# Per-group completion semaphores for the stores of h to DRAM and the loads that wait on them

A Trainium2 kernel in raw Bass, reviewed for correctness before it was run.

## The reference

~~~python
import numpy as np
import jax
import jax.numpy as jnp
def _softmax(x, axis=-1):
    return jax.nn.softmax(x, axis=axis)
def _gelu(x):
    return jax.nn.gelu(x, approximate=True)
def _silu(x):
    return jax.nn.silu(x)
def _sigmoid(x):
    return jax.nn.sigmoid(x)
def _layernorm(x, axis=-1, eps=1e-05):
    m = jnp.mean(x, axis=axis, keepdims=True)
    v = jnp.var(x, axis=axis, keepdims=True)
    return (x - m) / jnp.sqrt(v + eps)
def _scatter_add(tgt, idx, src, axis=0):
    return tgt.at[idx].add(src)
def _segment_sum(src, seg, n):
    return jax.ops.segment_sum(src, seg, n)
kernel_name = 'mk_rec_standalone_d1_rec_r8_a6d737'
def setup_inputs(seed: int=0):
    np.random.seed(seed)
    _w = jnp.asarray
    def _rec_inputs():
        import jax
        import jax.numpy as jnp
        _rk = jax.random.key(seed)
        r_x = -0.000112629 + 1.00026 * jax.random.normal(jax.random.fold_in(_rk, 1), (1024, 50, 300), jnp.float32)
        r_label_embedding = -1.64977e-06 + 0.999867 * jax.random.normal(jax.random.fold_in(_rk, 2), (1024, 200, 300), jnp.float32)
        return (r_x, r_label_embedding)
    r_x, r_label_embedding = _rec_inputs()
    def _L0_rec_setup():
        import jax, jax.numpy as jnp
        import numpy as np
        E, U, C, T, N, B, K = (300, 300, 4, 8, 50, 512, 200)
        P = E * (E - 1) // 2
        PAD = jnp.float32(-2 ** 32 + 1)
        def _attn_pool(x, mask, w_a, b_a, w_b):
            score = jnp.exp((x @ w_a + b_a) @ w_b)
            score = jnp.where(mask == 0, PAD, score)
            p = jax.nn.softmax(score, axis=1)
            return jnp.einsum('bne,bn->be', x, p[..., 0])
        key = jax.random.key(seed)
        ks = jax.random.split(key, 20)
        s = 0.02
        return {'x': jax.random.normal(ks[0], (B, N, E), jnp.float32), 'label_embedding': jax.random.normal(ks[1], (B, K, U), jnp.float32), 'w1': jax.random.normal(ks[2], (E, T), jnp.float32) * s, 'b1': jnp.zeros((T,), jnp.float32), 'w2': jax.random.normal(ks[3], (T, 1), jnp.float32) * s, 'w3': jax.random.normal(ks[4], (E, T), jnp.float32) * s, 'b3': jnp.zeros((T,), jnp.float32), 'w4': jax.random.normal(ks[5], (T, 1), jnp.float32) * s, 'w5': jax.random.normal(ks[6], (2 * E, E), jnp.float32) * s, 'b5': jnp.zeros((E,), jnp.float32), 'w6': jax.random.normal(ks[7], (E, E), jnp.float32) * s, 'b6': jnp.zeros((E,), jnp.float32), 'w7': jax.random.normal(ks[8], (P, E), jnp.float32) * s, 'b7': jnp.zeros((E,), jnp.float32), 'w8': jax.random.normal(ks[9], (2 * E, U), jnp.float32) * s, 'b8': jnp.zeros((U,), jnp.float32), 'v': jax.random.uniform(ks[10], (E, C), jnp.float32)}
    _L0_rec_all = _L0_rec_setup()
    _L0_rec_in = {k: v for k, v in _L0_rec_all.items() if k in ('w1', 'b1', 'w2', 'w3', 'b3', 'w4', 'w5', 'b5', 'w6', 'b6', 'w7', 'b7', 'w8', 'b8', 'v')}
    del _L0_rec_all
    return {'r_x': r_x, 'r_label_embedding': r_label_embedding, 'L0_rec_w1': _L0_rec_in['w1'], 'L0_rec_b1': _L0_rec_in['b1'], 'L0_rec_w2': _L0_rec_in['w2'], 'L0_rec_w3': _L0_rec_in['w3'], 'L0_rec_b3': _L0_rec_in['b3'], 'L0_rec_w4': _L0_rec_in['w4'], 'L0_rec_w5': _L0_rec_in['w5'], 'L0_rec_b5': _L0_rec_in['b5'], 'L0_rec_w6': _L0_rec_in['w6'], 'L0_rec_b6': _L0_rec_in['b6'], 'L0_rec_w7': _L0_rec_in['w7'], 'L0_rec_b7': _L0_rec_in['b7'], 'L0_rec_w8': _L0_rec_in['w8'], 'L0_rec_b8': _L0_rec_in['b8'], 'L0_rec_v': _L0_rec_in['v']}
def reference(r_x, r_label_embedding, L0_rec_w1, L0_rec_b1, L0_rec_w2, L0_rec_w3, L0_rec_b3, L0_rec_w4, L0_rec_w5, L0_rec_b5, L0_rec_w6, L0_rec_b6, L0_rec_w7, L0_rec_b7, L0_rec_w8, L0_rec_b8, L0_rec_v):
    import jax
    import jax.numpy as jnp
    def _L0_rec_ref(x, label_embedding, w1, b1, w2, w3, b3, w4, w5, b5, w6, b6, w7, b7, w8, b8, v):
        import jax, jax.numpy as jnp
        import numpy as np
        E, U, C, T, N, B, K = (300, 300, 4, 8, 50, 512, 200)
        P = E * (E - 1) // 2
        PAD = jnp.float32(-2 ** 32 + 1)
        def _attn_pool(x, mask, w_a, b_a, w_b):
            score = jnp.exp((x @ w_a + b_a) @ w_b)
            score = jnp.where(mask == 0, PAD, score)
            p = jax.nn.softmax(score, axis=1)
            return jnp.einsum('bne,bn->be', x, p[..., 0])
        mask = jnp.sign(jnp.sum(jnp.abs(x), axis=2))[..., None]
        q1 = _attn_pool(x, mask, w1, b1, w2)
        q2 = _attn_pool(x, mask, w3, b3, w4)
        h = jnp.concatenate([q1, q2], axis=1) @ w5 + b5
        f6 = h @ w6 + b6
        iu, ju = jnp.triu_indices(E, k=1)
        g = (v @ v.T)[iu, ju]
        cross = h[:, iu] * h[:, ju] * g
        f7 = cross @ w7 + b7
        out8 = jnp.concatenate([f6, f7], axis=1) @ w8 + b8
        return jnp.einsum('bu,bku->bk', out8, label_embedding)
    y = _L0_rec_ref(r_x, r_label_embedding, L0_rec_w1, L0_rec_b1, L0_rec_w2, L0_rec_w3, L0_rec_b3, L0_rec_w4, L0_rec_w5, L0_rec_b5, L0_rec_w6, L0_rec_b6, L0_rec_w7, L0_rec_b7, L0_rec_w8, L0_rec_b8, L0_rec_v)
    return y
_drawn_inputs = setup_inputs
def setup_inputs(seed=0):
    import zlib
    import numpy as np
    out = dict(_drawn_inputs(seed))
    spreads = {'L0_rec_b1': (0.0, 0.8),
     'L0_rec_b3': (0.0, 0.8),
     'L0_rec_b5': (0.0, 0.1),
     'L0_rec_b6': (0.0, 0.1),
     'L0_rec_b7': (0.0, 0.1),
     'L0_rec_b8': (0.0, 0.1)}
    factors = {'L0_rec_w1': 8.0, 'L0_rec_w2': 8.0, 'L0_rec_w3': 8.0, 'L0_rec_w4': 8.0}
    for name, (base, spread) in spreads.items():
        noise = np.random.default_rng([zlib.crc32(name.encode()), seed]).standard_normal(out[name].shape)
        drawn = base * np.exp(spread * noise) if base else spread * noise
        out[name] = jnp.asarray(drawn.astype(out[name].dtype))
    for name, factor in factors.items():
        out[name] = (out[name] * factor).astype(out[name].dtype)
    return out
~~~

## The kernel before

This version failed with a semaphore race:

~~~text
SemaphoreRace: SP (I-229) waits for semaphore $150 h_stored >= 576, which can be met by Pool (I-1124) (incremented it to 304), Pool (I-1125) (incremented it to 320), Pool (I-1126) (incremented it to 336), Pool (I-1127) (incremented it to 352), Pool (I-1128) (incremented it to 368), Pool (I-1129) (incremented it to 384), Pool (I-1130) (incremented it to 400), Pool (I-1131) (incremented it to 416), Pool (I-1132) (incremented it to 432), Pool (I-1133) (incremented it to 448), Pool (I-1134) (incremented it to 464), Pool (I-1135) (incremented it to 480), Pool (I-1136) (incremented it to 496), Pool (I-1137) (incremented it to 512), Pool (I-1138) (incremented it to 528), Pool (I-1139) (incremented it to 544), Pool (I-1140) (incremented it to 560), Pool (I-1141) (incremented it to 576) and also by Pool (I-1143) (incremented it to 592), Pool (I-1144) (incremented it to 608), Pool (I-1145) (incremented it to 624), Pool (I-1146) (incremented it to 640), Pool (I-1147) (incremented it to 656), Pool (I-1148) (incremented it to 672), Pool (I-1149) (incremented it to 688), Pool (I-1150) (incremented it to 704), Pool (I-1151) (incremented it to 720), Pool (I-1152) (incremented it to 736), Pool (I-1153) (incremented it to 752), Pool (I-1154) (incremented it to 768), Pool (I-1155) (incremented it t [cut]
~~~

~~~python
from contextlib import ExitStack
import concourse.bass as bass
import numpy as np
from concourse import mybir
F32 = mybir.dt.float32
U32 = mybir.dt.uint32
BF16 = mybir.dt.bfloat16
ALU = mybir.AluOpType
ACT = mybir.ActivationFunctionType
AX = mybir.AxisListType
P = 128
E = 300
PAD = float(-2 ** 32 + 1)
REST = E - 2 * P
FOLD = 4
QUAD = 4
CUSTOM = (4, 4, 1)
NA, NB, ND = 8, 8, 3
LEFTS = ("A32", "A64", "B32", "B64", "B96", "C")
def unit_table():
    units, buf = [], 0
    for k in range(NA):
        first = 1 if k == 0 else 0
        units.append(("A", buf, first, QUAD - first))
        units.append(("B", buf, 0, QUAD))
        if k == 0:
            units.append(("A32", buf, 0, 1))
        units.append(("A64", buf, first, QUAD - first))
        for left in ("B32", "B64", "B96", "C"):
            units.append((left, buf, 0, QUAD))
        buf += 1
    for k in range(NB):
        first = 1 if k == 0 else 0
        units.append(("B", buf, first, QUAD - first))
        if k == 0:
            units.append(("B32", buf, 0, 1))
        units.append(("B64", buf, first, QUAD - first))
        units.append(("C", buf, 0, QUAD))
        buf += 1
    for k in range(ND):
        units.append(("A", buf, 0, QUAD))
        units.append(("B", buf, 0, QUAD))
        buf += 1
    for n in CUSTOM:
        units.append(("own", buf, 0, n))
        buf += 2
    return units, buf
def tile_rows():
    p = np.arange(P)
    base = {"A": p, "B": P + p, "C": 2 * P + p % 32}
    for name in LEFTS[:-1]:
        base[name] = "AB".index(name[0]) * P + (p + int(name[1:])) % P
    units, _ = unit_table()
    tiles = []
    for left, buf, j0, n in units:
        for j in range(j0, j0 + n):
            if left == "own":
                break
            if buf < NA:
                right = (p + QUAD * buf + j) % P
            elif buf < NA + NB:
                right = P + (p + QUAD * (buf - NA) + j) % P
            else:
                right = 2 * P + 32 + (p + QUAD * (buf - NA - NB) + j) % 12
            tiles.append((base[left], right))
    half = np.concatenate([np.arange(64), P + np.arange(64)])
    tiles.append((half, half + 64))
    for i in range(7):
        q = p % REST
        tiles.append((2 * P + q, 2 * P + (q + 3 * i + 1 + p // REST) % REST))
    left, right = np.full(P, -1), np.full(P, -1)
    for r in range(4):
        for j in range(7):
            left[7 * r + j] = 2 * P + 40 + r
            right[7 * r + j] = 2 * P + (40 + r + 3 * j + 3) % REST
    left[28:50], right[28:50] = 2 * P + np.arange(22), 2 * P + np.arange(22) + 22
    tiles.append((left, right))
    return np.array([t[0] for t in tiles]), np.array([t[1] for t in tiles])
LAST_ROWS = 50
UNITS, BUFS = unit_table()
NU = len(UNITS)
OWN = NA + NB + ND
LAST_USE = [max(k for k, u in enumerate(UNITS) if u[1] == b or u[0] == "own" and u[1] == b - 1) for b in range(BUFS)]
NT = sum(u[3] for u in UNITS)
UNIT_TILE = [sum(u[3] for u in UNITS[:k]) for k in range(NU + 1)]
def rec_kernel(nc, x, label, w13, w24, w5, w6, w8, bcols, b8, w7p, vleft, vright, out):
    B, N, _ = x.shape
    K = label.shape[1]
    HID = w24.shape[0]
    VC = vleft.shape[1] // NT
    CHUNKS = [(c * P, min(P, E - c * P)) for c in range((E + P - 1) // P)]
    NCH = len(CHUNKS)
    NBT = B // P
    GB = 2
    G = NBT // GB
    L = GB * P
    NS = 2 * NBT
    GS = 2 * GB
    UB = P // FOLD
    M = 2 * UB
    PARTS = P // 2 // UB
    T = N // FOLD
    TT = PARTS * T
    CUTS = [(0, T)] if T <= 7 else [(0, 7), (7, T)]
    CHUNK = [(j, t0, t1) for j in range(PARTS) for t0, t1 in CUTS]
    XT = max(t1 - t0 for _, t0, t1 in CHUNK)
    XCH = len(CHUNK)
    XROWS = 2 * TT
    XSLOTS = 9
    HALVES = [GS] + [NS - GS] + [0] * (G - 1)
    FIRST = [sum(HALVES[:k]) for k in range(len(HALVES))]
    ROUNDS = [1 << k for k in range(FOLD.bit_length() - 1)]
    LR = 5
    LC = K // LR
    LSLOTS = 13
    SSLOTS = 2
    CSLOTS = 4
    WSLOTS = 3
    WUNITS = 2
    NWB = (NU + WUNITS - 1) // WUNITS
    AHEAD = 2
    WCOLS = WUNITS * QUAD * E
    HEAD_ROWS = 8
    X_UNTIL = 75
    LABEL_FROM = 11
    ctx = ExitStack()
    with ctx:
        def sb(name, shape, dt=F32):
            return ctx.enter_context(nc.sbuf_tensor(name, shape, dt))
        def sem(name):
            return ctx.enter_context(nc.semaphore(name))
        stream = sb("stream", [P, max(XSLOTS * XT, LSLOTS * LR) * E])
        xring = stream[:, 0:XSLOTS * XT * E].rearrange("p (k t e) -> p k t e", k=XSLOTS, t=XT)
        lring = stream[:, 0:LSLOTS * LR * E].rearrange("p (k r e) -> p k r e", k=LSLOTS, r=LR)
        wring = sb("wring", [P, WSLOTS, WCOLS])
        sring = sb("sring", [P, SSLOTS, QUAD * L])
        cring = sb("cring", [P, CSLOTS, QUAD * L])
        hT = sb("hT", [P, G, NCH, L])
        lefts = sb("lefts", [P, len(LEFTS), L])
        f6T = sb("f6T", [P, NCH, L])
        poolT = sb("poolT", [P, 2, NCH, 2, P // 2])
        flat = sb("flat", [P, 2, E])
        flat7 = sb("flat7", [P, GB, E])
        f7T = sb("f7T", [P, GB, NCH, P])
        wts = sb("wts", [P, TT, 2, UB])
        out8 = sb("out8", [P, 2 * GB, E])
        score = sb("score", [P, GB, K])
        w5sb = sb("w5sb", [P, 2 * NCH, E])
        w6sb = sb("w6sb", [P, NCH, E])
        w8sb = sb("w8sb", [P, 2 * NCH, E])
        ubc = sb("ubc", [P, 2, E + 1])
        onehot = sb("onehot", [P, UB])
        both = sb("both", [P, 2, UB])
        headmask = sb("headmask", [P, 2])
        den = sb("den", [P, 2, 2])
        denjunk = sb("denjunk", [P, 2])
        ident = sb("ident", [P, P])
        ones = sb("ones", [1, P])
        brow = sb("brow", [1, E])
        bcol = sb("bcol", [P, 3, NCH])
        gcol = sb("gcol", [P, NT])
        small = sb("small", [P, 3, 2, 3 * TT + 3 * PARTS])
        junk = sb("junk", [P, 2, 2, E], BF16)
        absjunk = sb("absjunk", [P, 2, E], BF16)
        absum = sb("absum", [P, 3, TT])
        masked = sb("masked", [P, 3, TT])
        padv = sb("padv", [P, 1])
        tick = sb("tick", [P, 1])
        w1T = cring[0:HID, 0, 0:2 * E + 2].rearrange("p (k e) -> p k e", k=2)
        w2sb = sb("w2sb", [HID, 2])
        w2bc = sb("w2bc", [HID, 2, P])
        scratch = wring[:].rearrange("p s c -> p (s c)")
        vl, vr, vp = (scratch[:, k * NT * VC:(k + 1) * NT * VC] for k in range(3))
        A_ROWS, B_ROWS = P + 64, P + 96
        C_ROWS, D_ROWS = P + REST - 1, P + 11
        hrows = [nc.dram_tensor(f"hrows{k}", [A_ROWS + B_ROWS + C_ROWS + D_ROWS, L], F32, kind="Internal").ap()
                 for k in range(G)]
        A0, B0, C0 = 0, A_ROWS, A_ROWS + B_ROWS
        D0 = C0 + C_ROWS
        STORES = 2 + -(-C_ROWS // REST) + -(-D_ROWS // 12)
        LEFT_LOADS = 9
        bank = [ctx.enter_context(nc.psum_tensor(f"bank{k}", [P, 512], F32)) for k in range(8)]
        acc, pooled, side = bank[0:4], bank[4:6], bank[6:8]
        setup_in = sem("setup_in")
        v_in = sem("v_in")
        w_in = sem("w_in")
        consts = sem("consts")
        vconsts = sem("vconsts")
        set_mm = sem("set_mm")
        u_ready = sem("u_ready")
        g_ready = sem("g_ready")
        x_in = [sem(f"x_in{k}") for k in range(XSLOTS)]
        l_in = [sem(f"l_in{k}") for k in range(LSLOTS)]
        s_in = [sem(f"s_in{k}") for k in range(SSLOTS)]
        left_in = sem("left_in")
        w7_in = [sem(f"w7_in{k}") for k in range(WSLOTS)]
        dots_done = sem("dots_done")
        abs_done = sem("abs_done")
        exp_done = sem("exp_done")
        link = sem("link")
        max_done = sem("max_done")
        prob_raw = sem("prob_raw")
        den_done = sem("den_done")
        wts_done = sem("wts_done")
        x_used = sem("x_used")
        pool_out = sem("pool_out")
        side_mm = sem("side_mm")
        side_ev = sem("side_ev")
        h_ready = sem("h_ready")
        a_stored = sem("a_stored")
        h_stored = sem("h_stored")
        c_ready = sem("c_ready")
        c_used = sem("c_used")
        w7_ready = sem("w7_ready")
        f7_out = sem("f7_out")
        out8_ready = sem("out8_ready")
        l_used = sem("l_used")
        out_stored = [sem(f"out_stored{k}") for k in range(2)]
        dots = [small[:, k, :, 0:TT] for k in range(3)]
        expo = [small[:, k, :, TT:2 * TT] for k in range(3)]
        prob = [small[:, k, :, 2 * TT:3 * TT] for k in range(3)]
        maxi = [small[:, k, :, 3 * TT:3 * TT + PARTS] for k in range(3)]
        maxo = [small[:, k, :, 3 * TT + PARTS:3 * TT + 2 * PARTS] for k in range(3)]
        part = [small[:, k, :, 3 * TT + 2 * PARTS:3 * TT + 3 * PARTS] for k in range(3)]
        by_part = lambda a: a.rearrange("p h (j t) -> p h j t", t=T)
        x_v = x.rearrange("(s b) (f t) e -> s (b f) t e", b=UB, f=FOLD)
        label_v = label.rearrange("(m p) (c r) e -> m p c r e", p=P, r=LR)
        out_v = out.rearrange("(m p) k -> m p k", p=P)
        TAIL_STEPS = GB * LC
        ROWS = [(c, t, hd) for c, (_, t0, t1) in enumerate(CHUNK) for t in range(t0, t1) for hd in range(2)]
        def x_rows_by(ph, u):
            if ph == -1:
                return min((u + 1) * HEAD_ROWS, HALVES[0] * XROWS)
            if ph == G:
                return 0
            return HALVES[ph + 1] * XROWS * min(u + 1, X_UNTIL) // X_UNTIL
        def labels_by(ph, u):
            if ph < 1 or u < 0:
                return 0
            if ph == G:
                return min((u + 1) * LR, GB * K)
            return GB * K * max(0, u + 1 - LABEL_FROM) // (NU - LABEL_FROM)
        def x_end(ph, s):
            u = 0
            while x_rows_by(ph, u) < (s + 1) * XROWS:
                u += 1
            return u
        def after_half(ph, u, head, late):
            if ph == G:
                return []
            back = head if ph == -1 else late
            return [FIRST[ph + 1] + s for s in range(HALVES[ph + 1]) if x_end(ph, s) + back == u]
        def last_step(ph):
            return {-1: x_end(-1, GS - 1) + 8, G: TAIL_STEPS}.get(ph, NU)
        EXP, SOFT, MAX, WEIGH = (0, 0), (1, 1), (1, 1), (2, 2)
        POOL, DEN, POOL_OUT = (2, 3), (6, 8), (6, 8)
        TURN, TURN_OUT = (6, 9), (6, 11)
        MIX, MIX_OUT = (6, 12), (6, 14)
        X_LOAD = (3, 4)
        F7_OUT, F7_TURN, F7_TURNED, OUT8, OUT8_OUT = 1, 2, 3, 4, 5
        F6, F6_OUT = 10, 11
        block = ctx.enter_context(nc.Block())
        @block.sync
        def _(sp):
            def rows_in(dst, src, s):
                full = E // P
                sp.dma_start(dst[:, 0:full, :], src[0:full * P, :].rearrange("(c p) n -> p c n", p=P)).then_inc(s, 16)
                sp.dma_start(dst[0:E - full * P, full, :], src[full * P:E, :]).then_inc(s, 16)
            def x_load(n):
                j, t0, t1 = CHUNK[n % XCH]
                sp.dma_start(xring[:, n % XSLOTS, 0:t1 - t0, :],
                             x_v[n // XCH * PARTS + j, :, t0:t1, :]).then_inc(x_in[n % XSLOTS], 16)
            def l_load(n):
                sp.dma_start(lring[:, n % LSLOTS], label_v[n // LC, :, n % LC]).then_inc(l_in[n % LSLOTS], 16)
            def turned(g, row, pitch, rows, tiles):
                return bass.AP(hrows[g].tensor, row * L, [[L, rows], [pitch * L, tiles], [1, L]])
            def left_load(g):
                sp.wait_ge(h_stored, 16 * STORES * (g + 1))
                for k, name in enumerate(LEFTS):
                    dst, s = lefts[:, k, :], left_in
                    if name == "C":
                        for q in range(4):
                            sp.dma_start(dst[32 * q:32 * q + 32], hrows[g][C0:C0 + 32]).then_inc(s, 16)
                    else:
                        row = (A0 if name[0] == "A" else B0) + int(name[1:])
                        sp.dma_start(dst, hrows[g][row:row + P]).then_inc(s, 16)
            def s_load(n):
                g, buf = n // BUFS, n % BUFS
                slot, s = sring[:, n % SSLOTS], s_in[n % SSLOTS]
                if buf == 0:
                    sp.wait_ge(a_stored, 16 * 2 * (g + 1))
                if buf < OWN:
                    row = (A0 + QUAD * buf if buf < NA else B0 + QUAD * (buf - NA) if buf < NA + NB
                           else D0 + QUAD * (buf - NA - NB))
                    src = bass.AP(hrows[g].tensor, row * L, [[L, P], [1, QUAD * L]])
                    sp.dma_start(slot, src).then_inc(s, 16)
                    if buf == 0:
                        left_load(g)
                    return
                tiles = slot.rearrange("p (j l) -> p j l", l=L)
                own, left = (buf - OWN) // 2, (buf - OWN) % 2
                if own < 2:
                    j0 = 1 - own
                    if own == 0:
                        half = 0 if left else 64
                        sp.dma_start(tiles[0:64, 0, :], hrows[g][A0 + half:A0 + half + 64]).then_inc(s, 16)
                        sp.dma_start(tiles[64:P, 0, :], hrows[g][B0 + half:B0 + half + 64]).then_inc(s, 16)
                    i0, ni = (0, 3) if own == 0 else (3, 4)
                    for k, (r0, r1) in enumerate(((0, REST), (REST, 2 * REST), (2 * REST, P))):
                        src = turned(g, C0, 0, r1 - r0, ni) if left else turned(g, C0 + 3 * i0 + 1 + k, 3, r1 - r0, ni)
                        sp.dma_start(tiles[r0:r1, j0:j0 + ni, :], src).then_inc(s, 16)
                else:
                    for r in range(4):
                        pitch = 0 if left else 3 * L
                        row = C0 + 40 + r + (0 if left else 3)
                        src = bass.AP(hrows[g].tensor, row * L, [[pitch, 7], [1, L]])
                        sp.dma_start(tiles[7 * r:7 * r + 7, 0, :], src).then_inc(s, 16)
                    row = C0 + (0 if left else 22)
                    sp.dma_start(tiles[28:LAST_ROWS, 0, :], hrows[g][row:row + 22]).then_inc(s, 16)
            sp.dma_start(w1T, w13.rearrange("h (k e) -> h k e", k=2)).then_inc(setup_in, 16)
            sp.dma_start(w2sb[:], w24).then_inc(setup_in, 16)
            for n in range(XSLOTS):
                x_load(n)
            rows_in(w5sb[:, 0:NCH], w5[0:E, :], w_in)
            rows_in(w5sb[:, NCH:2 * NCH], w5[E:2 * E, :], w_in)
            rows_in(w6sb, w6, w_in)
            rows_in(w8sb[:, 0:NCH], w8[0:E, :], w_in)
            rows_in(w8sb[:, NCH:2 * NCH], w8[E:2 * E, :], w_in)
            sp.dma_start(brow[:], b8.rearrange("(o e) -> o e", o=1)).then_inc(w_in, 16)
            sp.dma_start(bcol[:].rearrange("p k c -> p (k c)"), bcols).then_inc(w_in, 16)
            for ph in range(-1, G + 1):
                if ph == 0:
                    for n in range(SSLOTS):
                        s_load(n)
                if ph == 1:
                    sp.wait_ge(x_used, NS)
                    for n in range(LSLOTS):
                        l_load(n)
                for u in range(last_step(ph)):
                    if 0 <= ph < G:
                        for b in [b for b in range(BUFS) if LAST_USE[b] == u]:
                            n = ph * BUFS + b + SSLOTS
                            if n < G * BUFS:
                                sp.wait_ge(c_ready, ph * NU + u + 1)
                                s_load(n)
                    l0 = max(0, ph - 1) * GB * LC
                    for n in range(l0 + labels_by(ph, u - 1) // LR, l0 + labels_by(ph, u) // LR):
                        if n + LSLOTS < NBT * LC:
                            sp.wait_ge(l_used, n + 1)
                            l_load(n + LSLOTS)
                    for s in after_half(ph, u, *X_LOAD):
                        sp.wait_ge(x_used, s + 1)
                        for c in range(XCH):
                            n = s * XCH + c
                            if n + XSLOTS < NS * XCH:
                                x_load(n + XSLOTS)
        @block.gpsimd
        def _(pool):
            ki = [0]
            def step(ins):
                ki[0] += 1
                ins.then_inc(consts, 1)
                pool.wait_ge(consts, ki[0])
            step(nc.gpsimd.memset(ident[:], 0.0))
            step(nc.gpsimd.affine_select(out=ident[:], in_=ident[:], compare_op=ALU.not_equal, fill=1.0,
                                         base=0, pattern=[[-1, P]], channel_multiplier=1))
            def rows_out(g):
                pool.wait_ge(h_ready, GS * (g + 1))
                h, dst = hT[:, g], hrows[g]
                pool.dma_start(dst[B0:B0 + P], h[:, 1, :]).then_inc(h_stored, 16)
                pool.dma_start(dst[B0 + P:B0 + B_ROWS], h[0:B_ROWS - P, 1, :]).then_inc(h_stored, 16)
                for r in range(0, C_ROWS, REST):
                    n = min(REST, C_ROWS - r)
                    pool.dma_start(dst[C0 + r:C0 + r + n], h[0:n, 2, :]).then_inc(h_stored, 16)
                for r in range(0, D_ROWS, 12):
                    n = min(12, D_ROWS - r)
                    pool.dma_start(dst[D0 + r:D0 + r + n], h[32:32 + n, 2, :]).then_inc(h_stored, 16)
            def scores_out(m):
                pool.wait_ge(l_used, (m + 1) * LC)
                pool.dma_start(out_v[m], score[:, m % GB, :]).then_inc(out_stored[m % GB], 16)
            for g in range(G):
                rows_out(g)
            for m in range(NBT):
                scores_out(m)
            for b in range(GB):
                pool.wait_ge(out_stored[b], 16 * G)
        @block.tensor
        def _(pe):
            ops = [0]
            def side_bank():
                ops[0] += 1
                if ops[0] > 2:
                    pe.wait_ge(side_ev, ops[0] - 2)
                return side[(ops[0] - 1) % 2]
            def turn(src):
                dst = side_bank()
                for c, (o, n) in enumerate(CHUNKS):
                    mm = pe.transpose(dst[0:n, c * P:(c + 1) * P], src[:, o:o + n], ident[:])
                mm.then_inc(side_mm, 1)
            def pool_rows(s):
                if s >= 2:
                    pe.wait_ge(pool_out, s - 1)
                pe.wait_ge(wts_done, 2 * (s + 1))
                dst = pooled[s % 2]
                for t in range(T):
                    for j in range(PARTS):
                        c = next(c for c in range(XCH) if CHUNK[c][0] == j and CHUNK[c][1] <= t < CHUNK[c][2])
                        pe.matmul(dst[j * M:(j + 1) * M, 0:E], wts[:, j * T + t].rearrange("p h b -> p (h b)"),
                                  xring[:, (s * XCH + c) % XSLOTS, t - CHUNK[c][1], :], start=(t == 0), stop=(t == T - 1))
                for j in range(PARTS):
                    mm = pe.matmul(dst[j * M:(j + 1) * M, E:E + 2], both[:].rearrange("p h b -> p (h b)"),
                                   part[s % 3][:, :, j], start=True, stop=True)
                mm.then_inc(x_used, 1)
            def mix(s):
                pe.wait_ge(w_in, 16 * 12)
                dst = side_bank()
                pe.wait_ge(side_ev, ops[0] - 1)
                for c, (o, n) in enumerate(CHUNKS):
                    for q in range(2 * NCH):
                        nk = CHUNKS[q % NCH][1]
                        mm = pe.matmul(dst[0:n, c * P // 2:(c + 1) * P // 2], w5sb[0:nk, q, o:o + n],
                                       poolT[0:nk, s % 2, q % NCH, q // NCH, :],
                                       start=(q == 0), stop=(q == 2 * NCH - 1))
                mm.then_inc(side_mm, 1)
            def linear(g):
                pe.wait_ge(h_ready, GS * (g + 1))
                for o, n in CHUNKS:
                    dst = side_bank()
                    for c, (_, nk) in enumerate(CHUNKS):
                        mm = pe.matmul(dst[0:n, 0:L], w6sb[0:nk, c, o:o + n], hT[0:nk, g, c, :],
                                       start=(c == 0), stop=(c == NCH - 1))
                    mm.then_inc(side_mm, 1)
            def unit(g, u):
                _, _, j0, n = UNITS[u]
                k = g * NU + u
                if u == 0 and g >= 2:
                    pe.wait_ge(f7_out, (g - 1) * GB)
                pe.wait_ge(c_ready, k + 1)
                pe.wait_ge(w7_ready, k + 1)
                first = UNIT_TILE[u - u % WUNITS]
                for j in range(n):
                    t = UNIT_TILE[u] + j
                    rows = P if t < NT - 1 else LAST_ROWS
                    w = wring[0:rows, (g * NWB + u // WUNITS) % WSLOTS, (t - first) * E:(t - first + 1) * E]
                    for b in range(GB):
                        lhs = cring[0:rows, k % CSLOTS, (j0 + j) * L + b * P:(j0 + j) * L + (b + 1) * P]
                        mm = pe.matmul(acc[(g * GB + b) % 4][:, 0:E], lhs, w, start=(t == 0), stop=(t == NT - 1))
                mm.then_inc(c_used, 1)
            def last_layer(m):
                dst, b = side_bank(), m % GB
                pe.matmul(dst[:, 0:E], ones[:], brow[:], start=True, stop=False)
                for c, (_, n) in enumerate(CHUNKS):
                    pe.matmul(dst[:, 0:E], f6T[0:n, c, b * P:(b + 1) * P], w8sb[0:n, c, :], start=False, stop=False)
                for c, (_, n) in enumerate(CHUNKS):
                    mm = pe.matmul(dst[:, 0:E], f7T[0:n, b, c, :], w8sb[0:n, NCH + c, :],
                                   start=False, stop=(c == NCH - 1))
                mm.then_inc(side_mm, 1)
            pe.wait_ge(setup_in, 32)
            pe.wait_ge(vconsts, 3)
            for hd in range(2):
                pe.matmul(side[hd][:, 0:E + 1], w2bc[:, hd, :], w1T[:, hd, :],
                          start=True, stop=True).then_inc(set_mm, 1)
            pe.wait_ge(consts, 2)
            pe.wait_ge(u_ready, 2)
            pe.wait_ge(vconsts, 6)
            for ph in range(-1, G + 1):
                for u in range(last_step(ph)):
                    if 0 <= ph < G:
                        unit(ph, u)
                    for s in after_half(ph, u, *POOL):
                        pool_rows(s)
                    for s in after_half(ph, u, *TURN):
                        pe.wait_ge(pool_out, s + 1)
                        turn(flat[:, s % 2, :])
                    for s in after_half(ph, u, *MIX):
                        mix(s)
                    if ph >= 1 and u == F7_TURN:
                        for b in range(GB):
                            pe.wait_ge(f7_out, (ph - 1) * GB + b + 1)
                            turn(flat7[:, b, :])
                    if ph >= 1 and u == OUT8:
                        pe.wait_ge(side_ev, ops[0])
                        for b in range(GB):
                            last_layer((ph - 1) * GB + b)
                    if 0 <= ph < G and u == F6:
                        linear(ph)
        @block.scalar
        def _(act):
            ops = [0]
            def side_bank():
                ops[0] += 1
                act.wait_ge(side_mm, ops[0])
                return side[(ops[0] - 1) % 2]
            def cp(dst, src):
                return nc.scalar.activation(dst, src, ACT.Copy)
            def biased(dst, src, col):
                return nc.scalar.activation(dst, src, ACT.Identity, bias=col)
            def absolute(s, q):
                c, t, _ = ROWS[2 * q]
                n, k = s * XCH + c, s * TT + q
                at = CHUNK[c][0] * T + t
                if t == CHUNK[c][1]:
                    act.wait_ge(x_in[n % XSLOTS], 16 * (n // XSLOTS + 1))
                if k >= 2:
                    act.wait_ge(abs_done, k - 1)
                nc.scalar.activation(absjunk[:, k % 2, :], xring[:, n % XSLOTS, t - CHUNK[c][1], :], ACT.Abs,
                                     accum_out=absum[:, s % 3, at:at + 1]).then_inc(abs_done, 1)
            def exps(s):
                act.wait_ge(dots_done, TT * (s + 1))
                for hd in range(2):
                    ins = nc.scalar.activation(expo[s % 3][:, hd, :], dots[s % 3][:, hd, :], ACT.Exp,
                                               bias=ubc[:, hd, E:E + 1])
                ins.then_inc(exp_done, 1)
            def softexp(s):
                k = s % 3
                act.wait_ge(max_done, s + 1)
                nc.scalar.activation(prob[k], expo[k], ACT.Exp).then_inc(prob_raw, 1)
            def pools_out(s):
                act.wait_ge(den_done, 2 * (s + 1))
                nc.scalar.activation(flat[:, s % 2, :], pooled[s % 2][:, 0:E], ACT.Copy,
                                     scale=den[:, s % 2, 1:2]).then_inc(pool_out, 1)
            def pools_turned(s):
                src = side_bank()
                for c, (_, n) in enumerate(CHUNKS):
                    ins = cp(poolT[0:n, s % 2, c].rearrange("p h (j u) -> p h j u", u=UB),
                             src[0:n, c * P:(c + 1) * P].rearrange("p (j h u) -> p h j u", h=2, u=UB))
                ins.then_inc(side_ev, 1)
            def features_out(s):
                src, g, b = side_bank(), s // GS, s % GS * (P // 2)
                for c, (_, n) in enumerate(CHUNKS):
                    ins = biased(hT[0:n, g, c, b:b + P // 2], src[0:n, c * P // 2:(c + 1) * P // 2],
                                 bcol[0:n, 0, c:c + 1])
                ins.then_inc(side_ev, 1)
                act.wait_ge(side_ev, ops[0])
                act.sem_inc(h_ready, 1)
                if s % GS == GS - 1:
                    act.dma_start(hrows[g][A0:A0 + P], hT[:, g, 0, :]).then_inc(a_stored, 16)
                    act.dma_start(hrows[g][A0 + P:A0 + A_ROWS], hT[0:A_ROWS - P, g, 0, :]).then_inc(a_stored, 16)
            def linear_out():
                for c, (_, n) in enumerate(CHUNKS):
                    src = side_bank()
                    biased(f6T[0:n, c, :], src[0:n, 0:L], bcol[0:n, 1, c:c + 1]).then_inc(side_ev, 1)
            def f7_turned(b):
                src = side_bank()
                for c, (_, n) in enumerate(CHUNKS):
                    ins = biased(f7T[0:n, b, c, :], src[0:n, c * P:(c + 1) * P], bcol[0:n, 2, c:c + 1])
                ins.then_inc(side_ev, 1)
            def w7_load(n):
                g, k = n // NWB, n % NWB
                a, z = UNIT_TILE[k * WUNITS] * E, UNIT_TILE[min((k + 1) * WUNITS, NU)] * E
                if n >= WSLOTS:
                    before = n - WSLOTS
                    act.wait_ge(c_used, before // NWB * NU + min((before % NWB + 1) * WUNITS, NU))
                act.dma_start(wring[:, n % WSLOTS, 0:z - a], w7p[:, a:z]).then_inc(w7_in[n % WSLOTS], 16)
            def w7_scale(k):
                g, u = k // NU, k % NU
                n = g * NWB + u // WUNITS
                first = UNIT_TILE[u - u % WUNITS]
                if u % WUNITS == 0:
                    act.wait_ge(w7_in[n % WSLOTS], 16 * (n // WSLOTS + 1))
                for t in range(UNIT_TILE[u], UNIT_TILE[u + 1]):
                    w = wring[:, n % WSLOTS, (t - first) * E:(t - first + 1) * E]
                    ins = nc.scalar.activation(w, w, ACT.Copy, scale=gcol[:, t:t + 1])
                ins.then_inc(w7_ready, 1)
            act.dma_start(vl, vleft).then_inc(v_in, 16)
            act.dma_start(vr, vright).then_inc(v_in, 16)
            act.wait_ge(u_ready, 2)
            for ph in range(-1, G + 1):
                if ph == 0:
                    act.wait_ge(g_ready, 2)
                    for n in range(2):
                        w7_load(n)
                    for k in range(AHEAD):
                        w7_scale(k)
                for u in range(last_step(ph)):
                    rows0 = x_rows_by(ph, u - 1) if u else 0
                    for q in range((rows0 + 1) // 2, (x_rows_by(ph, u) + 1) // 2):
                        absolute(FIRST[ph + 1] + q // TT, q % TT)
                    for s in after_half(ph, u, *EXP):
                        exps(s)
                    for s in after_half(ph, u, *SOFT):
                        softexp(s)
                    if 0 <= ph < G:
                        if u % WUNITS == 0 and ph * NWB + u // WUNITS + 2 < G * NWB:
                            w7_load(ph * NWB + u // WUNITS + 2)
                        if ph * NU + u + AHEAD < G * NU:
                            w7_scale(ph * NU + u + AHEAD)
                    for s in after_half(ph, u, *POOL_OUT):
                        pools_out(s)
                    for s in after_half(ph, u, *TURN_OUT):
                        pools_turned(s)
                    for s in after_half(ph, u, *MIX_OUT):
                        act.wait_ge(w_in, 16 * 12)
                        features_out(s)
                    if ph >= 1 and u == F7_OUT:
                        act.wait_ge(c_used, ph * NU)
                        for b in range(GB):
                            m = (ph - 1) * GB + b
                            cp(flat7[:, b, :], acc[m % 4][:, 0:E]).then_inc(f7_out, 1)
                    if ph >= 1 and u == F7_TURNED:
                        for b in range(GB):
                            f7_turned(b)
                    if ph >= 1 and u == OUT8_OUT:
                        for b in range(GB):
                            m = (ph - 1) * GB + b
                            src = side_bank()
                            if m >= 2 * GB:
                                act.wait_ge(l_used, (m - 2 * GB + 1) * LC)
                            cp(out8[:, m % (2 * GB), :], src[:, 0:E]).then_inc(side_ev, 1)
                            act.wait_ge(side_ev, ops[0])
                            act.sem_inc(out8_ready, 1)
                    if 0 <= ph < G and u == F6_OUT:
                        linear_out()
        @block.vector
        def _(dve):
            nc.vector.memset(ones[:], 1.0).then_inc(vconsts, 1)
            nc.vector.memset(padv[:], PAD).then_inc(vconsts, 1)
            dve.wait_ge(setup_in, 32)
            nc.vector.tensor_copy(w2bc[:], w2sb[:].unsqueeze(2).to_broadcast([HID, 2, P])).then_inc(vconsts, 1)
            for hd in range(2):
                dve.wait_ge(set_mm, hd + 1)
                nc.vector.tensor_copy(ubc[:, hd, :], side[hd][:, 0:E + 1]).then_inc(u_ready, 1)
            dve.wait_ge(v_in, 32)
            nc.vector.tensor_tensor(vp, vl, vr, ALU.mult).then_inc(g_ready, 1)
            dve.wait_ge(g_ready, 1)
            nc.vector.tensor_reduce(gcol[:], vp.rearrange("p (t c) -> p t c", c=VC), AX.X, ALU.add).then_inc(g_ready, 1)
            dve.wait_ge(u_ready, 2)
            dve.wait_ge(consts, 2)
            nc.vector.tensor_reduce(onehot[:], ident[:].rearrange("p (u f) -> p u f", f=FOLD), AX.X,
                                    ALU.add).then_inc(vconsts, 1)
            nc.vector.tensor_reduce(headmask[:], ident[:].rearrange("p (j h u) -> p h j u", h=2, u=UB), AX.XY,
                                    ALU.add).then_inc(vconsts, 1)
            dve.wait_ge(vconsts, 5)
            nc.vector.tensor_copy(both[:], onehot[:].unsqueeze(1).to_broadcast([P, 2, UB])).then_inc(vconsts, 1)
            dve.wait_ge(vconsts, 6)
            def score_row(s, r):
                c, t, hd = ROWS[r]
                at = CHUNK[c][0] * T + t
                n = s * XCH + c
                if t == CHUNK[c][1] and hd == 0:
                    dve.wait_ge(x_in[n % XSLOTS], 16 * (n // XSLOTS + 1))
                k = s * TT + r // 2
                if r % 2 == 0 and k >= 2:
                    dve.wait_ge(dots_done, k - 1)
                ins = nc.vector.scalar_tensor_tensor(
                    out=junk[:, k % 2, r % 2, :], in0=xring[:, n % XSLOTS, t - CHUNK[c][1], :], scalar=1.0,
                    in1=ubc[:, hd, 0:E], op0=ALU.mult, op1=ALU.mult, accum_out=dots[s % 3][:, hd, at:at + 1])
                if r % 2 == 1:
                    ins.then_inc(dots_done, 1)
            LINKS = 3 + 2 * len(ROUNDS)
            def linked(ins, n, j):
                ins.then_inc(link, 1)
                dve.wait_ge(link, n * LINKS + j)
            def carry():
                nc.vector.memset(tick[:], 0.0)
            def maxima(n):
                k = n % 3
                dve.wait_ge(exp_done, n + 1)
                dve.wait_ge(abs_done, (n + 1) * TT)
                linked(nc.vector.tensor_scalar(masked[:, k, :], absum[:, k, :], 0.0, None, ALU.is_equal), n, 1)
                carry()
                for hd in range(2):
                    ins = nc.vector.copy_predicated(expo[k][:, hd, :], masked[:, k, :].bitcast(U32),
                                                    padv[:].to_broadcast([P, TT]))
                linked(ins, n, 2)
                linked(nc.vector.tensor_reduce(maxi[k], by_part(expo[k]), AX.X, ALU.max), n, 3)
                carry()
                for i, d in enumerate(ROUNDS):
                    linked(nc.vector.stream_shuffle(maxo[k], maxi[k], [q ^ d for q in range(32)]), n, 4 + 2 * i)
                    linked(nc.vector.tensor_tensor(maxi[k], maxi[k], maxo[k], ALU.max), n, 5 + 2 * i)
                nc.vector.tensor_tensor(by_part(expo[k]), by_part(expo[k]),
                                        maxi[k].unsqueeze(3).to_broadcast([P, 2, PARTS, T]),
                                        ALU.subtract).then_inc(max_done, 1)
            def weights(n):
                k = n % 3
                dve.wait_ge(prob_raw, n + 1)
                if n >= 1:
                    dve.wait_ge(x_used, n)
                nc.vector.tensor_tensor(
                    wts[:], prob[k].rearrange("p h t -> p t h").unsqueeze(3).to_broadcast([P, TT, 2, UB]),
                    onehot[:].unsqueeze(1).unsqueeze(1).to_broadcast([P, TT, 2, UB]), ALU.mult).then_inc(wts_done, 1)
                nc.vector.tensor_reduce(part[k], by_part(prob[k]), AX.X, ALU.add).then_inc(wts_done, 1)
            def denominators(n):
                dve.wait_ge(x_used, n + 1)
                nc.vector.scalar_tensor_tensor(
                    out=denjunk[:], in0=pooled[n % 2][:, E:E + 2], scalar=1.0, in1=headmask[:], op0=ALU.mult,
                    op1=ALU.mult, accum_out=den[:, n % 2, 0:1]).then_inc(den_done, 1)
                dve.wait_ge(den_done, 2 * n + 1)
                nc.vector.reciprocal(den[:, n % 2, 1:2], den[:, n % 2, 0:1]).then_inc(den_done, 1)
            def products(g, u):
                left, buf, j0, n = UNITS[u]
                k, nb = g * NU + u, g * BUFS + buf
                rows = P if u < NU - 1 else LAST_ROWS
                if u == 0:
                    dve.wait_ge(h_ready, GS * (g + 1))
                dve.wait_ge(s_in[nb % SSLOTS], 16 * landed(g, buf))
                if left == "own":
                    dve.wait_ge(s_in[(nb + 1) % SSLOTS], 16 * landed(g, buf + 1))
                if k >= CSLOTS:
                    dve.wait_ge(c_used, k - CSLOTS + 1)
                cut = lambda a: a[0:rows, j0 * L:(j0 + n) * L].rearrange("p (j l) -> p j l", l=L)
                if left == "own":
                    in0 = cut(sring[:, (nb + 1) % SSLOTS])
                else:
                    one = hT[:, g, "AB".index(left), :] if left in ("A", "B") else lefts[:, LEFTS.index(left), :]
                    in0 = one.unsqueeze(1).to_broadcast([P, n, L])
                if u == 2:
                    dve.wait_ge(left_in, 16 * LEFT_LOADS * (g + 1))
                nc.vector.tensor_tensor(cut(cring[:, k % CSLOTS]), in0, cut(sring[:, nb % SSLOTS]),
                                        ALU.mult).then_inc(c_ready, 1)
            def loads_of(buf):
                return 1 if buf < OWN else (5, 5, 3, 3, 5, 5)[buf - OWN]
            def landed(g, buf):
                n = g * BUFS + buf
                return sum(loads_of(k % BUFS) for k in range(n % SSLOTS, n + 1, SSLOTS))
            def label_row(m, q):
                n, r = m * LC + q // LR, q % LR
                if q == 0:
                    dve.wait_ge(out8_ready, m + 1)
                    if m >= GB:
                        dve.wait_ge(out_stored[m % GB], 16 * (m // GB))
                if r == 0:
                    dve.wait_ge(l_in[n % LSLOTS], 16 * (n // LSLOTS + 1))
                row_in = lring[:, n % LSLOTS, r, :]
                ins = nc.vector.scalar_tensor_tensor(
                    out=row_in, in0=row_in, scalar=1.0, in1=out8[:, m % (2 * GB), :], op0=ALU.mult, op1=ALU.mult,
                    accum_out=score[:, m % GB, q:q + 1])
                if r == LR - 1:
                    ins.then_inc(l_used, 1)
            for ph in range(-1, G + 1):
                for u in range(last_step(ph)):
                    if 0 <= ph < G:
                        products(ph, u)
                    for r in range(x_rows_by(ph, u - 1) if u else 0, x_rows_by(ph, u)):
                        score_row(FIRST[ph + 1] + r // XROWS, r % XROWS)
                    for q in range(labels_by(ph, u - 1), labels_by(ph, u)):
                        label_row((ph - 1) * GB + q // K, q % K)
                    for s in after_half(ph, u, *MAX):
                        maxima(s)
                    for s in after_half(ph, u, *WEIGH):
                        weights(s)
                    for s in after_half(ph, u, *DEN):
                        denominators(s)
def kernel(**inputs):
    import concourse.bacc as bacc
    from concourse.bass_utils import run_bass_kernel_spmd
    given = {name: np.asarray(a) for name, a in inputs.items()}
    par = lambda name: given["L0_rec_" + name]
    left, right = tile_rows()
    lo, hi = np.minimum(left, right), np.maximum(left, right)
    full = left >= 0
    pair = np.where(full, lo * (E - 1) - lo * (lo - 1) // 2 + hi - lo - 1, 0)
    assert np.array_equal(np.sort(pair[full]), np.arange(E * (E - 1) // 2))
    def by_row(a, index):
        taken = a[np.where(full, index, 0)]
        taken[~full] = 0
        return np.ascontiguousarray(taken.transpose(1, 0, 2).reshape(P, -1))
    def cols(b):
        padded = np.zeros((3 * P,), b.dtype)
        padded[:E] = b
        return padded.reshape(3, P).T
    x = given["r_x"]
    rows = -(-x.shape[1] // FOLD) * FOLD
    padded_x = np.zeros((x.shape[0], rows, x.shape[2]), x.dtype)
    padded_x[:, :x.shape[1]] = x
    arrays = {
        "x": padded_x,
        "label": given["r_label_embedding"],
        "w13": np.concatenate([par("w1").T, par("b1")[:, None], par("w3").T, par("b3")[:, None]], 1),
        "w24": np.concatenate([par("w2"), par("w4")], 1),
        "w5": par("w5"),
        "w6": par("w6"),
        "w8": par("w8"),
        "bcols": np.concatenate([cols(par("b5")), cols(par("b6")), cols(par("b7"))], 1),
        "b8": par("b8"),
        "w7p": by_row(par("w7"), pair),
        "vleft": by_row(par("v"), left),
        "vright": by_row(par("v"), right),
    }
    arrays = {f"in_{name}": np.ascontiguousarray(a) for name, a in arrays.items()}
    nc = bacc.Bacc("TRN2", target_bir_lowering=False, num_devices=1)
    args = [nc.dram_tensor(name, a.shape, mybir.dt.from_np(a.dtype), kind="ExternalInput").ap()
            for name, a in arrays.items()]
    users, labels = given["r_label_embedding"].shape[:2]
    args.append(nc.dram_tensor("scores", (users, labels), F32, kind="ExternalOutput").ap())
    rec_kernel(nc, *args)
    r = run_bass_kernel_spmd(nc, [arrays], core_ids=[0])
    return r.results[0]["scores"]
~~~

## The change

Each group of 256 users writes its transposed feature block h to a DRAM scratch `hrows[g]`: the A rows from ACT, the B, C and D rows from Pool. SP reads these rows back as shifted tiles for the pair products. The stores of different groups may now be in flight together, so each group gets its own `a_stored[g]` and `h_stored[g]`. A wait for one group then counts that group's stores alone.

~~~diff
--- before.py
+++ after.py
@@ -206,10 +206,10 @@
         pool_out = sem("pool_out")
         side_mm = sem("side_mm")
         side_ev = sem("side_ev")
         h_ready = sem("h_ready")
-        a_stored = sem("a_stored")
-        h_stored = sem("h_stored")
+        a_stored = [sem(f"a_stored{g}") for g in range(G)]
+        h_stored = [sem(f"h_stored{g}") for g in range(G)]
         c_ready = sem("c_ready")
         c_used = sem("c_used")
         w7_ready = sem("w7_ready")
         f7_out = sem("f7_out")
@@ -274,9 +274,9 @@
                 sp.dma_start(lring[:, n % LSLOTS], label_v[n // LC, :, n % LC]).then_inc(l_in[n % LSLOTS], 16)
             def turned(g, row, pitch, rows, tiles):
                 return bass.AP(hrows[g].tensor, row * L, [[L, rows], [pitch * L, tiles], [1, L]])
             def left_load(g):
-                sp.wait_ge(h_stored, 16 * STORES * (g + 1))
+                sp.wait_ge(h_stored[g], 16 * STORES)
                 for k, name in enumerate(LEFTS):
                     dst, s = lefts[:, k, :], left_in
                     if name == "C":
                         for q in range(4):
@@ -287,9 +287,9 @@
             def s_load(n):
                 g, buf = n // BUFS, n % BUFS
                 slot, s = sring[:, n % SSLOTS], s_in[n % SSLOTS]
                 if buf == 0:
-                    sp.wait_ge(a_stored, 16 * 2 * (g + 1))
+                    sp.wait_ge(a_stored[g], 16 * 2)
                 if buf < OWN:
                     row = (A0 + QUAD * buf if buf < NA else B0 + QUAD * (buf - NA) if buf < NA + NB
                            else D0 + QUAD * (buf - NA - NB))
                     src = bass.AP(hrows[g].tensor, row * L, [[L, P], [1, QUAD * L]])
@@ -366,16 +366,16 @@
                                          base=0, pattern=[[-1, P]], channel_multiplier=1))
             def rows_out(g):
                 pool.wait_ge(h_ready, GS * (g + 1))
                 h, dst = hT[:, g], hrows[g]
-                pool.dma_start(dst[B0:B0 + P], h[:, 1, :]).then_inc(h_stored, 16)
-                pool.dma_start(dst[B0 + P:B0 + B_ROWS], h[0:B_ROWS - P, 1, :]).then_inc(h_stored, 16)
+                pool.dma_start(dst[B0:B0 + P], h[:, 1, :]).then_inc(h_stored[g], 16)
+                pool.dma_start(dst[B0 + P:B0 + B_ROWS], h[0:B_ROWS - P, 1, :]).then_inc(h_stored[g], 16)
                 for r in range(0, C_ROWS, REST):
                     n = min(REST, C_ROWS - r)
-                    pool.dma_start(dst[C0 + r:C0 + r + n], h[0:n, 2, :]).then_inc(h_stored, 16)
+                    pool.dma_start(dst[C0 + r:C0 + r + n], h[0:n, 2, :]).then_inc(h_stored[g], 16)
                 for r in range(0, D_ROWS, 12):
                     n = min(12, D_ROWS - r)
-                    pool.dma_start(dst[D0 + r:D0 + r + n], h[32:32 + n, 2, :]).then_inc(h_stored, 16)
+                    pool.dma_start(dst[D0 + r:D0 + r + n], h[32:32 + n, 2, :]).then_inc(h_stored[g], 16)
             def scores_out(m):
                 pool.wait_ge(l_used, (m + 1) * LC)
                 pool.dma_start(out_v[m], score[:, m % GB, :]).then_inc(out_stored[m % GB], 16)
             for g in range(G):
@@ -533,10 +533,10 @@
                 ins.then_inc(side_ev, 1)
                 act.wait_ge(side_ev, ops[0])
                 act.sem_inc(h_ready, 1)
                 if s % GS == GS - 1:
-                    act.dma_start(hrows[g][A0:A0 + P], hT[:, g, 0, :]).then_inc(a_stored, 16)
-                    act.dma_start(hrows[g][A0 + P:A0 + A_ROWS], hT[0:A_ROWS - P, g, 0, :]).then_inc(a_stored, 16)
+                    act.dma_start(hrows[g][A0:A0 + P], hT[:, g, 0, :]).then_inc(a_stored[g], 16)
+                    act.dma_start(hrows[g][A0 + P:A0 + A_ROWS], hT[0:A_ROWS - P, g, 0, :]).then_inc(a_stored[g], 16)
             def linear_out():
                 for c, (_, n) in enumerate(CHUNKS):
                     src = side_bank()
                     biased(f6T[0:n, c, :], src[0:n, 0:L], bcol[0:n, 1, c:c + 1]).then_inc(side_ev, 1)
~~~

## The check

The check is the build for the chip, then a run in the instruction-level simulator with its race detector on. The run must end, and the outputs must be finite and agree with the reference within bounds. The ways it can end:

A. it passes
B. a data race: two accesses to the same memory (SBUF, PSUM or DRAM) that nothing orders, a PSUM bank conflict among them
C. a semaphore race: a wait that different increments can meet, or an increment or clear that is not ordered with a wait and can change what the wait sees
D. deadlock or hang: instructions wait on each other for ever, whether the build finds the cycle, the simulator stops, or the run times out
E. NaN or inf turns up in an output or on the way
F. wrong values: finite, but they differ from the reference by more than the check allows
G. a read of memory that was never written or still holds another tile's data, or an access out of bounds
H. the build refuses the kernel: no space, an operand or instruction that the hardware rules do not allow, or a check of the builder such as low-precision accumulation
I. the chip stops the program with an error

## The review, before the run

Sizes: B=1024, so NBT=8, G=4, NS=16, GS=4. N is padded to 52, so T=13, TT=26, XCH=4. NU=91, BUFS=25, NT=351. `HALVES` is [4, 12, 0, 0, 0], so h for groups 1 to 3 is all produced during phase 0. Their stores can be in flight together. The Trainium skill's page "DMA: Bandwidth & Descriptors" says DMAs from one engine need not complete in order, so a cumulative count across groups was unsound.

**The changed semaphores.** `rows_out(g)` issues 2 stores for B, 4 for C (171 rows by 44) and 12 for D (139 rows by 12). That is 18 = `STORES`, so `sp.wait_ge(h_stored[g], 16 * STORES)` needs every increment that semaphore ever gets. ACT issues two A stores per group, matched by `sp.wait_ge(a_stored[g], 16 * 2)`. `g` is `s // GS` in `features_out`, `n // BUFS` in `s_load` and the argument in `rows_out`. No use of the old names is left. There are six more semaphores, 65 in all; h_stored was $150, so the 256 limit is far off.

**Cumulative DMA counters that remain.**
- `left_in`: 9 loads per group. `left_load(g+1)` follows `sp.wait_ge(c_ready, ph * NU + u + 1)` at u=90, since LAST_USE[23] is NU-1. DVE passed its group g wait at u==2, long before. The same wait protects `lefts` from being overwritten early.
- `s_in`: a slot is refilled only after the `c_ready` of its buffer's last unit. `loads_of` gives 1 for a plain buffer and (5,5,3,3,5,5) for own buffers, matching the calls in `s_load`. 25 is odd, so slots swap between groups, but every user takes the modulus of the global index.
- `x_in`: load n+9 follows `x_used >= s+1`, which comes after both the DVE and the ACT wait through `abs_done` and `wts_done`.
- `l_in`: load n+13 follows `l_used >= n+1`. `w7_in`: ACT waits before it issues the next load of the slot.
- `out_stored[m % GB]`: the next store follows `l_used`, which comes after DVE's wait. The final 16*G counts four stores.
- `w_in`: 10 + 2 = 12 loads. `setup_in` and `v_in`: two each, all waited for.

**Reused memory.** `stream` passes from x to labels behind `sp.wait_ge(x_used, NS)`. `hT` and `hrows` are per group. `out8` has four slots behind `l_used >= (m-3)*40`. In `small`, the slot of half s-3 is released through `max_done`, `exp_done` and `x_used` before half s writes it. `flat`, `poolT` and `pooled` alternate behind `side_mm` and `pool_out`.

**PSUM.** PE and ACT take side banks in the same order. In phase 0 PE does linear at 10, turns at 15, 21, … and mixes at 18, 24, …; ACT follows at 11, 17, 23, … and 20, 26, …. Later phases run 2, 4, 10 against 3, 5, 11. Group 2 returns to acc banks 0 and 1 after `f7_out >= 2`.

**Hang.** The last `x_end(0, s)` is 74, so MIX_OUT falls at 88, below 91, and every h is produced in phase 0, without any of SP's loads for group 1. ACT's `w7_load` at step u needs PE unit u-1, whose weights were scaled by step u-2. The first `w7_load` of a phase needs `c_used >= 91*ph`, which PE reaches unaided. Labels take 5 rows a step from u=11 to 90, exactly 400. SP's label wait at step u matches DVE's block at that step.

**Shapes and bounds.** A reads end at row 158 or 191 of 192, B at 223 of 224, D at 138 of 139. 350*128+50 = 44850 pairs. The last unit uses 50 rows in the products and in the matmul. Six-row x chunks are read only to six rows.

**Numerics.** They are untouched by this diff: fp32 products and sums, with padded rows masked by `PAD`.

Least trust goes to phases 1 to 3, because the earlier report concerned SP's wait for group 1 and may have stopped the run there. `left_in`, `s_in` and the label ring across the group boundary are the places to suspect, and each closed on a `c_ready` or `l_used` wait.

Chances: A 87%, B 3%, C 4%, D 2%, E 0.5%, F 2%, G 0.5%, H 0.5%, I 0.5%.
Forecast: A

## The result

The version passed the check.

## Why

The earlier version failed on one wait, and the two versions differ only in the semaphores shown in the diff. The pass therefore shows that the split removed the reported race, and that the lines left alone passed behind it.

**What the old count could not tell apart.** A group issues 2 + 4 + 12 = 18 Pool stores, so one group is worth 288. The report's wait, `h_stored >= 576`, is the wait for group 1. The increments to 304 … 576 are group 1's 18 stores. Those shown from 592 on are group 2's.

Both groups can be in flight together because `HALVES` is [4, 12, 0, 0, 0]. By the schedule, ACT finishes the h of groups 1, 2 and 3 at steps 38, 63 and 88 of phase 0. SP asks for group 1 only after step 90's product. DMAs complete in no fixed order, so a later group's completions could fill an earlier group's count.

**What orders it now.** `sp.wait_ge(h_stored[g], 16 * STORES)` needs 288, which is all that this semaphore ever receives, so no other increment can meet it. `sp.wait_ge(a_stored[g], 16 * 2)` does the same for the two A stores. In `s_load` the B, C and D rows are read only after buffer 0, whose load is followed by `left_load(g)`, so one wait covers them all.

**The slip that would have broken it.** If the factor `(g + 1)` had stayed beside the new index, group 1 would ask 576 of a semaphore that stops at 288, and SP would wait for ever (not run). A store left on a fixed index would leave the waits of the other three groups short (not run).

**Counters that stay cumulative.** These are sound because each refill waits until the previous count has been consumed.
- `left_in`: group g+1's nine loads follow `sp.wait_ge(c_ready, ph * NU + u + 1)` at u = 90. DVE passed its own `left_in` wait at u = 2 of the same group.
- `s_in`: a slot is reloaded only after the `c_ready` of its last unit. DVE waits for 1, 5 or 3 loads as `loads_of` states, matching the calls in `s_load`.
- `l_in` and `x_in`: reloads follow `sp.wait_ge(l_used, n + 1)` and `sp.wait_ge(x_used, s + 1)`.
- `out_stored`: DVE waits for a score slot's earlier store before writing it, and the next store of that slot follows `l_used`.

**Memory.** Each group has its own `hT[:, g]` and `hrows[g]`, so a late store meets no newer data. The label ring takes over `stream` after `sp.wait_ge(x_used, NS)`. Group 2 returns to accumulator banks 0 and 1 after `pe.wait_ge(f7_out, (g - 1) * GB)`.

**Not settled.** The old report is cut, and its shown part names only `h_stored`. The old `a_stored` had the same form, and SP waits on it earlier in code order. The report comes from a later wait of SP, so in the failing run SP had already passed group 1's wait on the old `a_stored` without a report; no run shows whether the old waits for groups 2 and 3 would have been reported. The margin of the outputs against the bounds is not shown.

## On a chip

No chip run is shown, so timing and the numerical margin on silicon stay open. The Trainium skill's page "ScalarE: Activation LUTs" gives `exp` a measured error of up to 165 ULP over inputs in [1, 2), and this kernel applies `ACT.Exp` twice, with a mask and the subtraction of a maximum between; no run above says whether the simulator reproduces that error.

## The review in hindsight

The forecast was right. The deciding step was counting what each new semaphore can ever receive: 18 stores against `16 * STORES` and two against `16 * 2`, with the `(g + 1)` factor gone. It also explained from `HALVES` why several groups' stores can overlap, which is the cause behind the earlier report.

The second useful step was to assume that the old failure might have hidden later ones. It went through `left_in`, `s_in`, `x_in`, `l_in` and `out_stored`, and named for each the wait that holds back the next increment.

One phrase is loose. The review says that PE reaches `c_used >= 91*ph` "unaided", but PE still needs DVE's `c_ready` for the last units of the phase. The conclusion stands: DVE's last products need no later ACT step, and `w7_scale` has already run two units ahead.

## What to carry to other kernels

When one DMA semaphore counts several batches, check whether batch k+1 can be issued before the waiter has passed its wait for batch k. If it can, give each batch its own semaphore; the Trainium skill's page "DMA: Bandwidth & Descriptors" asks for one per in-flight slot. After such a split, recount each wait against all that its own semaphore receives. For a counter left cumulative, it is enough that each new batch is issued only after every engine that waits for the earlier batch has passed its wait.
